# A change to a kernel

A Trainium2 kernel in raw Bass. Each change is traced through the code before it is run; then its result is given, and at the end why.

## The inputs

From the reference program:

~~~python
kernel_name = 'mk_prb_d1_jaxref_r2_d10c29'
_drawn_inputs = setup_inputs
def setup_inputs(seed: int=0):
    np.random.seed(seed)
    _w = jnp.asarray
    def _L0_attn_setup():
        import jax, jax.numpy as jnp
        import numpy as np
        B, S, D, H = (4, 1024, 512, 16)
        HD = D // H
        key = jax.random.key(seed)
        ks = jax.random.split(key, 5)
        s = 1.0 / np.sqrt(D)
        return {'x': jax.random.normal(ks[0], (B, S, D), dtype=jnp.float32), 'W_attn': jax.random.normal(ks[1], (D, 3 * D), dtype=jnp.float32) * s, 'b_attn': jnp.zeros((3 * D,), dtype=jnp.float32), 'W_proj': jax.random.normal(ks[2], (D, D), dtype=jnp.float32) * s, 'b_proj': jnp.zeros((D,), dtype=jnp.float32)}
    _L0_attn_in = _L0_attn_setup()
    def _L0_ffn_setup():
        import jax, jax.numpy as jnp
        import numpy as np
        BLOCK = 16
        _GRID = jnp.array([0.0, 0.5, 1.0, 1.5, 2.0, 3.0, 4.0, 6.0], dtype=jnp.float32)
        _MID = jnp.array([0.25, 0.75, 1.25, 1.75, 2.5, 3.5, 5.0], dtype=jnp.float32)
        def fp4_quant_dequant(x):
            shape = x.shape
            xb = x.reshape(shape[:-1] + (shape[-1] // BLOCK, BLOCK))
            scale = jnp.max(jnp.abs(xb), axis=-1, keepdims=True) / 6.0
            scale = jnp.maximum(scale, jnp.float32(1e-12))
            xn = xb / scale
            idx = jnp.searchsorted(_MID, jnp.abs(xn))
            q = _GRID[idx] * jnp.sign(xn) * scale
            return q.reshape(shape)
        def fp4_linear(x, w):
            xq = fp4_quant_dequant(x)
            wq = fp4_quant_dequant(w)
            return jnp.einsum('bsk,nk->bsn', xq, wq)
        key = jax.random.key(seed)
        k1, k2, k3, k4 = jax.random.split(key, 4)
        H, I = (512, 1408)
        x = jax.random.normal(k1, (4, 2048, H), dtype=jnp.float32)
        w_gate = jax.random.normal(k2, (I, H), dtype=jnp.float32) * 0.02
        w_up = jax.random.normal(k3, (I, H), dtype=jnp.float32) * 0.02
        w_down = jax.random.normal(k4, (H, I), dtype=jnp.float32) * 0.02
        return {'x': x, 'w_gate': w_gate, 'w_up': w_up, 'w_down': w_down}
    _L0_ffn_in = _L0_ffn_setup()
    _d = {'L0_attn_x': _L0_attn_in['x'], 'L0_attn_W_attn': _L0_attn_in['W_attn'], 'L0_attn_b_attn': _L0_attn_in['b_attn'], 'L0_attn_W_proj': _L0_attn_in['W_proj'], 'L0_attn_b_proj': _L0_attn_in['b_proj'], 'L0_ffn_w_gate': _L0_ffn_in['w_gate'], 'L0_ffn_w_up': _L0_ffn_in['w_up'], 'L0_ffn_w_down': _L0_ffn_in['w_down']}
    _x0 = _d['L0_attn_x']
    _d['L0_attn_x'] = jax.random.normal(jax.random.fold_in(jax.random.key(seed), 1), (8, 1024, 512), dtype=_x0.dtype)
    del _x0
    return _d
def setup_inputs(seed=0):
    import zlib
    import numpy as np
    out = dict(_drawn_inputs(seed))
    spreads = {'L0_attn_b_attn': (0.0, 0.1), 'L0_attn_b_proj': (0.0, 0.1)}
    factors = {}
    for name, (base, spread) in spreads.items():
        noise = np.random.default_rng([zlib.crc32(name.encode()), seed]).standard_normal(out[name].shape)
        drawn = base * np.exp(spread * noise) if base else spread * noise
        out[name] = jnp.asarray(drawn.astype(out[name].dtype))
    for name, factor in factors.items():
        out[name] = (out[name] * factor).astype(out[name].dtype)
    return out
~~~

## The kernel

This version passes the check below. Parts that the changes do not touch are left out, as marked.

~~~python
from contextlib import ExitStack
import concourse.bass as bass
from concourse import mybir
from concourse.alu_op_type import AluOpType as ALU
F32 = mybir.dt.float32
F16 = mybir.dt.float16
BF16 = mybir.dt.bfloat16
U32 = mybir.dt.uint32
ACT = mybir.ActivationFunctionType
AX = mybir.AxisListType
NEG = -3.0e38
D = 512
H = 16
HD = 32
T = 1024
NF = 1408
# ... lines 17 to 23 left out
        self.sem = sem
        self.val = None
        self.end = None
class Ring:
    def __init__(self, n, name="", free=()):
        self.free = [list(free) for _ in range(n)]
        self.held = [False] * n
        self.i = 0
# ... lines 32 to 37 stand in the diff
        assert not self.held[s], "ring " + self.name
        self.held[s] = True
        return s, list(self.free[s])
    def give(self, s, toks):
        self.held[s] = False
        self.free[s] = list(toks)
class Cost:
# ... lines 45 to 47 left out
    def size(ap):
        n = 1
# ... lines 50 to 62 stand in the diff
        return 109
# ... lines 64 to 80 stand in the diff
        return 68 + 1.04 * self.size(in_)
    def tensor_reduce(self, out, in_, axis, op, apply_absolute_value=False):
# ... lines 83 to 91 left out
    def memset(self, ap, v):
        return 68 + 0.5 * self.size(ap)
    def affine_select(self, out, in_, compare_op, fill, base, pattern, channel_multiplier):
# ... lines 95 to 100 stand in the diff
        self.prio, self.tok, self.before, self.ch = prio, tok, before, ch
        self.done = False
class Program:
    ENG = ("pe", "act", "dve", "pool", "sp")
# ... lines 105 to 111 left out
        self.now = -1e9
# ... lines 113 to 117 left out
    def sem(self, name):
        self.sems.append(Sem(self.ctx, self.nc, name))
        return self.sems[-1]
    def at(self, t, fn):
        self.k += 1
        key = (-max(t, self.now), -self.k)
        lo, hi = 0, len(self.plan)
        while lo < hi:
            mid = (lo + hi) // 2
            if self.plan[mid][0] < key:
                lo = mid + 1
            else:
                hi = mid
        self.plan.insert(lo, (key, fn))
    def stream(self, items):
        it = iter(items)
        def step(cur):
            if cur is None:
                return
            t, ready, fn = cur
            if self.now < t:
                self.at(t, lambda: step(cur))
            elif not ready():
                self.late += 1
                assert self.late < 400000, "a stream never gets ready"
                self.at(self.now + 0.02, lambda: step(cur))
            else:
                fn()
                self.at(self.now, lambda: step(next(it, None)))
        step(next(it, None))
# ... lines 148 to 153 left out
    def put(self, eng, fn, waits=(), sem=None, n=1, ch=None):
        ch = sem if ch is None else ch
        assert ch is not None
        tok = None
        if sem is not None:
            tok = Tok(sem)
            sem.last = tok
        self.k += 1
        op = Op(fn, list(waits), sem, n, fn(self.cost[eng]), (self.now + self.dt, self.k), tok, self.step.get(eng), ch)
        self.step[eng] = op
        self.chains[eng].setdefault(ch, []).append(op)
        return tok
    def order(self):
        heads = {e: {c: 0 for c in self.chains[e]} for e in self.ENG}
        free = {e: 0.0 for e in self.ENG}
# ... lines 169 to 171 left out
        while left:
# ... lines 173 to 195 left out
            if op.sem is not None:
                op.sem.n += op.n
                op.tok.val = op.sem.n
# ... lines 199 to 208 left out
    def play(self, eng, e):
        seen = {}
        for op in self.q[eng]:
            for w in op.waits:
                if seen.get(w.sem, 0) < w.val:
# ... lines 214 to 216 left out
            if op.sem is not None:
                ins.then_inc(op.sem.h, op.n)
# ... lines 219 to 243 left out
LS = 2.65
DPV = 0.36
QS = 16.0
# ... lines 247 to 252 stand in the diff
def ffn_phase(nc, pr, mem, bank, top, a0, ident, cvec, scl, stat, scr, scw, xf, of, NB):
    at, put, sem = pr.at, pr.put, pr.sem
    NT = 8 * NB
    ended = [q.last for q in pr.sems if q.last is not None]
    top[0] = a0
# ... lines 258 to 260 left out
    xs = mem([2, D], F32)
    xtb = mem([2, D], BF16)
    xT = mem([2, 2, 4, 128], F16)
    sg = mem([2, NF], F32)
# ... lines 265 to 270 stand in the diff
    hm = mem([2, 4, 88], F32)
    fs = mem([4, 4], F32)
    s_w = [sem(f"f_w{i}") for i in range(3)]
# ... lines 274 to 294 stand in the diff
    def pe(ch, fn, w, s):
        return put("pe", fn, w, s, ch="f_" + ch)
    def on(eng, s):
        return lambda fn, w=(): put(eng, fn, w, s)
    act_silu, act_abs, act_hi = on("act", s_as), on("act", s_ab), on("act", s_ah)
    dve_x, dve_h, dve_q, dve_lo, dve_out = (on("dve", q) for q in (s_dx, s_dh, s_dq, s_dl, s_do))
# ... lines 301 to 311 left out
    def x_chain(i, t0):
# ... lines 313 to 341 left out
        def o7():
# ... lines 343 to 345 left out
            d["q"] = pool_x(lambda e: e.tensor_tensor(blk(xs[:, s]), blk(xs[:, s]), bc(xm[:, s, 3]), ALU.mult), [t])
        for n, o in enumerate((o0, o1, o2, o3, o4, o5, o6, o7)):
            at(t0 + (0.0, 0.05, 0.1, 0.13, 0.16, 0.24, 0.28, 0.34)[n], o)
# ... lines 349 to 368 stand in the diff
        w_ = wu if up else wg
        def one(m):
# ... lines 371 to 399 left out
    def h_chain(i, t0):
# ... lines 401 to 434 left out
        def o7():
            h_ = d["hh"]
            t = dve_q(lambda e: e.scalar_tensor_tensor(hh[:, h_], htb[:, p], KQ, hh[:, h_], ALU.max, ALU.subtract),
                    [d["t"]])
            d["q"] = pool_q(lambda e: e.tensor_tensor(blk(hh[:, h_]), blk(hh[:, h_]), bc(hm[:, p, 3]), ALU.mult),
# ... lines 440 to 467 stand in the diff
        s = d["r1"]
        t = put("sp", lambda e: e.dma_start(r1[:, s], scr[128 * i:128 * i + 128, :]), w + ended, s_r[s], 16)
        d["rl"] = pool_r(lambda e: e.tensor_tensor(r1[:, s], r1[:, s], cvec, ALU.add), [t])
    def down(i):
        d = st[i]
        def one(m):
            if m == 0:
                d["db"], d["dw"] = dr.take()
            b = d["db"]
# ... lines 477 to 483 stand in the diff
                    o_, ow = ro_r.take()
                    s = d["r1"]
                    td = dve_out(lambda e: e.scalar_tensor_tensor(ro[:, o_], bank(DB[b]), fs[:, i % 4, 3:4], r1[:, s],
                                                              ALU.mult, ALU.add), [tp, d["rl"]] + ow)
                    d["fin"] = td
                    dr.give(b, [td])
                    r1_r.give(s, [td])
                    ro_r.give(o_, [put("sp", lambda e: e.dma_start(of[128 * i:128 * i + 128, :], ro[:, o_]), [td],
                                       s_o[o_], 16)])
# ... lines 493 to 530 stand in the diff
    ctx = ExitStack()
    with ctx:
# ... lines 533 to 539 stand in the diff
        def mem(free, dt, base=None):
            n = 1
            for f in free:
                n *= f
            size = n * (2 if dt in (F16, BF16) else 4)
            off = top[0] if base is None else base
            if base is None:
                top[0] += (size + 31) // 32 * 32
                assert top[0] <= 207 * 1024, top[0]
            v = arena[:, off // 4:(off + size + 3) // 4]
            if dt != F32:
                v = v.bitcast(dt)
            if len(free) == 2:
                v = v.rearrange("p (a b) -> p a b", a=free[0])
            elif len(free) == 3:
                v = v.rearrange("p (a b c) -> p a b c", a=free[0], b=free[1])
            elif len(free) == 4:
                v = v.rearrange("p (a b c d) -> p a b c d", a=free[0], b=free[1], c=free[2])
            return v
        def bank(i, w=512, o=0):
            return ps[:, i * 512 + o:i * 512 + o + w]
        xf = x.rearrange("b t d -> (b t) d")
        of = out.rearrange("b t d -> (b t) d")
        dst_r1 = scr if ffn else of
        ident = mem([128], F32)
        cvec = mem([D], F32)
        scl = mem([64], F32)
# ... lines 567 to 575 left out
        xh = mem([3, 4, 512], F16)
        xl = mem([3, 4, 512], F16)
        raw = mem([2, 2, 1024], F16)
# ... lines 579 to 594 stand in the diff
        expo = mem([4], F32)
        bqk = mem([8], F32)
        R = mem([2, 16, 2], F32)
# ... lines 598 to 602 left out
        mm = mem([2, 128], F16)
        ol = mem([2, 4, 32], F32)
        uu = ol
        rc = mem([2, 4], F32)
# ... lines 607 to 613 stand in the diff
        WDT = 2.8 if NB > 1 else 0.2
        s_cst = sem("cst")
# ... lines 616 to 635 stand in the diff
                          sem=s_wld[k], n=16))
        tpw = put("sp", lambda e: e.dma_start(wpst, W_proj.rearrange("(k p) n -> p k n", p=128)), sem=s_pld, n=16)
        for dst, src in ((bl[0:12, :], b_attn.rearrange("(c p) -> c p", p=128)),
                         (bpb, b_proj.partition_broadcast(128))):
            tb = put("sp", lambda e, d=dst, s=src: e.dma_start(d, s), sem=s_bld, n=16)
        def pool_c(fn, w=()):
            return put("pool", fn, w, s_cst)
# ... lines 643 to 647 left out
        c3 = pool_c(lambda e: e.memset(maskb, 0.0))
        pool_c(lambda e: e.memset(expo, -0.5))
# ... lines 650 to 658 stand in the diff
                                         pattern=[[0, 1]], channel_multiplier=1), [c7])
        pool_c(lambda e: e.affine_select(out=be, in_=be, compare_op=ALU.is_ge, fill=0.0, base=-16,
                                         pattern=[[0, 1]], channel_multiplier=1), [c8])
        c5 = pool_c(lambda e: e.affine_select(out=identb, in_=identb, compare_op=ALU.not_equal, fill=1.0, base=0,
                                              pattern=[[-1, 128]], channel_multiplier=1), [c1])
        c6 = pool_c(lambda e: e.affine_select(out=maskw[:, 384:512], in_=maskw[:, 384:512], compare_op=ALU.is_ge,
                                              fill=NEG, base=0, pattern=[[-1, 128]], channel_multiplier=1), [c2])
        t_cst = pool_c(lambda e: e.affine_select(out=maskb, in_=maskb, compare_op=ALU.is_ge, fill=NEG, base=0,
# ... lines 667 to 672 stand in the diff
                     [tw[k]], s_sa)
            t_wq.append(dv(lambda e, k=k: e.scalar_tensor_tensor(wql[:, k, 0:1024], wst[:, k, 0:1024], QS,
                                                                 wqh[:, k, 0:1024], ALU.mult, ALU.subtract), [ta]))
        tp = put("pe", lambda e: e.transpose(bank(1)[:, 0:12], bl[0:12, :], ident[0:12, 0:12]), [tb, t_cst], s_sp)
# ... lines 677 to 712 left out
        t_bvb = s_su.last
        for k in range(4):
# ... lines 715 to 723 stand in the diff
        s_xn = sem("x_norm")
        s_g = sem("g_full")
        s_hi = sem("hi_act")
        s_lo = sem("lo_dve")
        s_stk = [[sem(f"stack_{n}{i}") for i in range(NST)] for n in "qk"]
        s_mrw = [sem(f"mrow{i}") for i in range(NST // 2)]
# ... lines 730 to 735 left out
        s_pf = sem("p_f32")
        s_pl = sem("p_lo")
# ... lines 738 to 755 stand in the diff
        v_ready = {}
        jobs = []
        run = {"cur": None, "i": 0, "on": False, "k": 0}
        def job(t, steps, early=0.0, ready=lambda: True):
            def submit():
                run["k"] += 1
                jobs.append((t - early, run["k"], steps, ready))
                if not run["on"]:
                    run["on"] = True
                    tick()
            at(t, submit)
# ... lines 767 to 786 left out
        def x_half(b, hf, t0):
# ... lines 788 to 820 left out
            def norm(j):
                s, _ = slots[j]
                i = 8 * b + 4 * hf + j
# ... lines 824 to 850 stand in the diff
            yield t0 - 0.55, yes, aggr
            yield t0 - 0.5, yes, eps
            for i, f in enumerate((n1, n2, n3, n4)):
# ... lines 854 to 874 stand in the diff
            def ev(which, hf, g, tg):
                o = slice(512 * hf, 512 * hf + 512)
# ... lines 877 to 882 left out
                def lo():
# ... lines 884 to 887 left out
                    if g4 == 3 and which == 1:
                        xt_ring.give(xt_of[b, hf][0], [tg, v_ready[b, 1]])
                    if hf == 1:
# ... lines 891 to 898 stand in the diff
                            for row, part in enumerate(((0, 1, 0), (0, 0, 1))[which]):
                                tk = put("sp", lambda e, sl=sl, row=row, part=part, j=j, dst=dst: e.dma_start(
# ... lines 901 to 905 left out
                        raw_free[which] = toks
                at(pr.now + 0.08, lo)
# ... lines 908 to 914 stand in the diff
                    if n == 0 and tp == 0:
                        vp_of[b, hv] = vp_ring.take()
                    tt = 2 * tp + j
                    xt, _ = xt_of[b, tt // 4]
                    xx = xl if p == 2 else xh
                    ww = wql if p == 1 else wqh
                    o = 128 * (tt % 4)
                    c = 1024 + 256 * hv
# ... lines 923 to 929 stand in the diff
                        src = bank(GB[g]).rearrange("p (h c) -> p h c", c=32)
                        ta = put("act", lambda e: e.activation(dst[:, :, 0:32], src, ACT.Copy), [tg] + vw, s_hi)
                        def lo():
                            tl = put("dve", lambda e: e.tensor_tensor(dst[:, :, 33:65], src, dst[:, :, 0:32],
                                                                      ALU.subtract), [ta], s_lo)
                            g_ring.give(g, [tl])
                            v_ready[b, hv] = tl
                        at(pr.now + 0.08, lo)
# ... lines 938 to 944 stand in the diff
            w = w + [q_ready[hh, 0], q_ready[hh, 1]]
            for n, (t, k0, wd, col, diag, r) in enumerate(S_UNITS[i]):
                last = n == len(S_UNITS[i]) - 1
                tg = put("pe", lambda e, t=t, k0=k0, wd=wd, col=col, n=n: e.matmul(
# ... lines 949 to 964 left out
        def m_chain(pair, tk):
# ... lines 966 to 971 left out
            def tr():
                st["b"] = s_ring.take()
                b_, w = st["b"]
                st["t"] = put("pe", lambda e: e.transpose(bank(SB[b_])[0:32, 0:128],
                                                          mr[:, par].rearrange("p a b -> p (a b)"), ident),
                              w + [st["r"]], s_mt, ch="s")
                m_free[par] = [st["t"]]
# ... lines 979 to 987 left out
            def m2():
                sl = st["s"]
                t2 = put("dve", lambda e: e.scalar_tensor_tensor(mm[0:32, sl, :], ma[0:32, :], al[0:32, 0:1],
# ... lines 991 to 1005 left out
        pp = {}
# ... lines 1007 to 1066 left out
        def o_evac(hh, ob, tg):
# ... lines 1068 to 1081 left out
            def mul():
                tm = put("dve", lambda e: e.tensor_tensor(yt[:, ys, :, 32 * j:32 * j + 32], uu[:, s],
                                                          rc[:, s].unsqueeze(2).to_broadcast([128, 4, 32]), ALU.mult),
# ... lines 1085 to 1109 stand in the diff
                s, w = xr_ring.take()
                row = b * T + 128 * t
                st["x", t] = (s, put("sp", lambda e: e.dma_start(xr[:, s, :], xf[row:row + 128, :]), w, s_xrl[s], 16))
            def mm_one(t, g4, p, n):
                def f(g, gw):
# ... lines 1115 to 1119 left out
                    if n == 11:
                        if t % 4 == 3:
                            proj_done[b, t // 4] = tg
                        if t < 7:
# ... lines 1124 to 1138 stand in the diff
            for t in range(8):
                job(t0 + 0.02 * t, [(216, mm_one(t, n // 3, n % 3, n)) for n in range(12)],
                    ready=lambda t=t: (b, 3, t // 4) in yT_ready)
# ... lines 1142 to 1146 left out
        pr.stream(x_stream())
        pr.stream((hh + (i + 0.5) / 9, lambda hh=hh: s_ring.ok() and (hh, 1) in q_ready,
# ... lines 1149 to 1155 stand in the diff
        s_wp = sem("w_pool")
        s_wa = sem("w_act")
        s_wt = sem("w_pe")
        s_wo = [sem(f"wo{i}") for i in range(2)]
        wring = Ring(2, "wf")
        wo_ring = Ring(1, "wo")
# ... lines 1162 to 1169 left out
        yes = lambda: True
# ... lines 1171 to 1217 left out
        def w_chunk(t0, m, w, r, c, cw):
            if True:
# ... lines 1220 to 1259 left out
                def o7():
                    s_ = st["s"]
                    t = put("dve", lambda e: e.scalar_tensor_tensor(wf[:, s_, 0:cw], wtb[:, s_, 0:cw], KQ,
                                                                    wf[:, s_, 0:cw], ALU.max, ALU.subtract),
                            [st["t"]], s_wd)
# ... lines 1265 to 1293 stand in the diff
        if ffn:
            pr.stream(w_max(0.0, 0.2))
# ... lines 1296 to 1332 left out
def kernel(**inputs):
# ... lines 1334 to 1339 left out
    for name in _INS:
        a = _np.ascontiguousarray(inputs[name])
        arrays[f"in_{name}_dram"] = a
        args.append(nc.dram_tensor(f"in_{name}_dram", a.shape, _mybir.dt.from_np(a.dtype), kind="ExternalInput").ap())
    for i, (shape, dtype) in enumerate(_OUTS):
        dt = _mybir.dt.from_np(_np.dtype(dtype))
        args.append(nc.dram_tensor(f"out_{i}_dram", shape, dt, kind="ExternalOutput").ap())
# ... lines 1347 to 1350 left out
~~~

## The check

Each version is built for the chip and then run in the instruction-level simulator with its race detector on. The run must end, and the outputs must be finite and agree with the reference within bounds. A version can fail by a data race, a semaphore race, a deadlock, NaN or inf, wrong values, a read of memory that it has not written, or a refusal by the build. The simulator fills memory that was never written with NaN and refuses most reads of bytes that still belong to an earlier tile. The race detector takes semaphore waits and drains, with what follows from them, as order. Queue order serves between TensorE's matmuls and transposes, except in the row-tile case below; on another engine it does not order a compute instruction's write after an earlier compute instruction's read, whatever the distance. It also counts as data races, when nothing orders them, two engines on one PSUM bank and 32-partition quadrant, reads included; two matmuls from different row tiles of one tiling mode into one bank and quadrant; and two Pool instructions in which different Q7 cores both read or both write the same 16 partitions, the cores being counted from each operand's start partition. A wait on an engine's compute instruction covers its earlier compute instructions. Most reads of SBUF or PSUM bytes last written under another tensor's name are refused, padding included.

## Change 1, to the kernel above

~~~diff
--- before.py
+++ after.py
@@ -32,6 +32,8 @@
         self.name = name
     def ok(self):
         return not self.held[self.i % len(self.free)]
+    def room(self, n):
+        return not any(self.held[(self.i + j) % len(self.free)] for j in range(n))
     def take(self):
         s = self.i % len(self.free)
         self.i += 1
@@ -50,13 +52,16 @@
         for d in ap.shape[1:]:
             n *= d
         return n
-    def elem(self, out, ins, two=False):
+    def elem(self, out, ins, two=False, scalars=()):
         n = self.size(out)
         if self.eng == "pool":
-            return 110 + (1.9 if two else 1.0) * n
+            if two and len(ins[1].shape) == 3 and len(out.shape) == 3:
+                return 147 + 1.67 * n
+            return 47 + ((2.3 if ins[1].dtype == F32 else 2.08) if two else 1.0) * n
+        t = 68 + 61 * sum(not isinstance(a, (int, float, type(None))) for a in scalars)
         if not two and all(a.space != "PSUM" for a in ins):
-            return 68 + 0.52 * n
-        return 68 + 1.04 * n
+            return t + 0.52 * n
+        return t + 1.04 * n
     def matmul(self, out, lhsT, rhs, start=True, stop=True, skip_group_check=False):
         return max(self.size(out) * 0.42, 25) * (4 if lhsT.dtype == F32 else 1)
     def transpose(self, out, in_, identity):
@@ -64,17 +69,19 @@
     def activation(self, out, in_, func, bias=0.0, scale=1.0):
         t = 50 + 0.833 * self.size(out)
         if in_.space != "PSUM":
-            t += 93
+            t += 44
         for a in (bias, scale):
             if not isinstance(a, (int, float)):
                 t += 93
         return t
     def tensor_tensor(self, out, in0, in1, op):
+        if op == ALU.pow:
+            return 958
         return self.elem(out, (in0, in1), True)
     def scalar_tensor_tensor(self, out, in0, scalar, in1, op0, op1):
-        return self.elem(out, (in0, in1), True)
+        return self.elem(out, (in0, in1), True, (scalar,))
     def tensor_scalar(self, out, in0, s1, s2, op0, op1=None):
-        return self.elem(out, (in0,))
+        return self.elem(out, (in0,), False, (s1, s2))
     def tensor_copy(self, out, in_):
         return self.elem(out, (in_,))
     def reduce_max(self, out, in_, axis):
@@ -95,6 +102,8 @@
         return 110 + self.size(out)
     def dma_start(self, out, in_):
         return 650
+    def dma_start_transpose(self, out, in_):
+        return 700
 class Op:
     def __init__(self, fn, waits, sem, n, ns, prio, tok, before, ch):
         self.fn, self.waits, self.sem, self.n, self.ns = fn, waits, sem, n, ns
@@ -247,6 +256,11 @@
 SC = HD ** -0.5 / (QS * QS)
 PB = 6.931471805599453
 NST = 12
+NPF = 4
+NPP = 5
+NYT = 2
+NTC = 3
+NXR = 3
 RATE = 6100.0
 KQ = 2.0 ** 22 + 2.0 ** 15
 NUDGE = -(1.0 - 2.0 ** -23)
@@ -265,6 +279,8 @@
     hh = mem([3, NF], F32)
     htb = mem([2, NF], BF16)
     hT = mem([2, 2, 11, 128], F16)
+    xc = mem([2, 2, D], F16)
+    hc = mem([2, 2, NF], F16)
     r1 = mem([2, D], F32)
     ro = mem([2, D], F32)
     xm = mem([2, 4, 32], F32)
@@ -274,21 +290,23 @@
     s_x = [sem(f"f_x{i}") for i in range(2)]
     s_r = [sem(f"f_r{i}") for i in range(2)]
     s_o = [sem(f"f_o{i}") for i in range(2)]
-    s_pg, s_pt, s_pd = sem("f_pe_gu"), sem("f_pe_tr"), sem("f_pe_down")
+    s_pg, s_pd = sem("f_pe_gu"), sem("f_pe_down")
+    s_xT = [sem(f"f_xT{i}") for i in range(2)]
+    s_hT = [sem(f"f_hT{i}") for i in range(2)]
     s_as, s_ab, s_ah = sem("f_act_silu"), sem("f_act_abs"), sem("f_act_hi")
     s_dx, s_dh, s_dq, s_dl, s_do = (sem("f_dve_" + n) for n in ("x", "h", "hq", "lo", "out"))
     s_px, s_pq, s_pr = sem("f_pool_x"), sem("f_pool_h"), sem("f_pool_r")
     for i, dst in enumerate((wg, wu, wd)):
         for p in range(2):
-            put("sp", lambda e, dst=dst, p=p, i=i: e.dma_start(dst[:, p].rearrange("p k n -> p (k n)"), scw[i, p]),
-                ended, s_w[i], 16)
+            src = scw[i, p].rearrange("(n k) -> n k", k=NF if i == 2 else D)
+            put("sp", lambda e, dst=dst, p=p, src=src: e.dma_start_transpose(dst[:, p], src), ended, s_w[i], 16)
     t_w = [q.last for q in s_w]
-    gr, tr, dr = Ring(4, "fG"), Ring(2, "fT"), Ring(2, "fD")
-    for r in (gr, tr, dr):
+    gr, dr = Ring(6, "fG"), Ring(2, "fD")
+    for r in (gr, dr):
         r.free = [list(ended) for _ in r.free]
-    GB, TB, DB = (0, 1, 2, 3), (4, 5), (6, 7)
-    xs_r, xT_r, sg_r, hh_r, hT_r, r1_r, ro_r = (Ring(n) for n in (2, 2, 2, 3, 2, 2, 2))
-    for r in (xs_r, xT_r, sg_r, hh_r, hT_r, r1_r, ro_r):
+    GB, DB = (0, 1, 2, 3, 4, 5), (6, 7)
+    xs_r, xT_r, sg_r, hh_r, hT_r, r1_r, ro_r, xc_r, hc_r = (Ring(n) for n in (2, 2, 2, 3, 2, 2, 2, 2, 2))
+    for r in (xs_r, xT_r, sg_r, hh_r, hT_r, r1_r, ro_r, xc_r, hc_r):
         r.free = [list(ended) for _ in r.free]
     CH = ((0, 512), (512, 512), (1024, 384))
     st = [dict() for _ in range(NT + 2)]
@@ -349,20 +367,17 @@
     def x_tr(i):
         d = st[i]
         s = d["xs"]
-        b, w = tr.take()
-        bk = bank(TB[b])
-        for k in range(4):
-            tp = pe("tr", lambda e, k=k: e.transpose(bk[:, 128 * k:128 * k + 128], xs[:, s, 128 * k:128 * k + 128], ident),
-                    w + [d["q"]], s_pt if k == 3 else None)
-        xs_r.give(s, [tp])
+        c, cw = xc_r.take()
+        ta = act_hi(lambda e: e.activation(xc[:, c, 0], xs[:, s], ACT.Copy), [d["q"]] + cw)
+        tl = dve_lo(lambda e: e.tensor_tensor(xc[:, c, 1], xs[:, s], xc[:, c, 0], ALU.subtract), [ta])
+        xs_r.give(s, [tl])
         d["xT"], w = xT_r.take()
         x_ = d["xT"]
-        src = bk.rearrange("p (k t) -> p k t", k=4)
-        ta = act_hi(lambda e: e.activation(xT[:, x_, 0], src, ACT.Copy), [tp] + w)
-        def lo():
-            d["xr"] = dve_lo(lambda e: e.tensor_tensor(xT[:, x_, 1], src, xT[:, x_, 0], ALU.subtract), [ta])
-            tr.give(b, [d["xr"]])
-        at(pr.now + 0.03, lo)
+        for p in range(2):
+            td = put("sp", lambda e, p=p: e.dma_start_transpose(xT[:, x_, p], xc[:, c, p]), [(ta, tl)[p]] + w,
+                     s_xT[x_], 16)
+        xc_r.give(c, [td])
+        d["xr"] = td
     def gu(i, c, up):
         d = st[i]
         o, n = CH[c]
@@ -440,28 +455,20 @@
                           [t, d["t4"]])
         for n, o in enumerate((o1, o2, o3, o4, o5, o6, o7)):
             at(t0 + (0.04, 0.12, 0.15, 0.2, 0.32, 0.38, 0.45)[n], o)
-    def h_tr(i, c):
+    def h_tr(i):
         d = st[i]
         h_ = d["hh"]
-        b, w = tr.take()
-        bk = bank(TB[b])
-        k0, n = ((0, 4), (4, 4), (8, 3))[c]
-        for k in range(n):
-            tp = pe("tr", lambda e, k=k: e.transpose(bk[:, 128 * k:128 * k + 128],
-                                               hh[:, h_, 128 * (k0 + k):128 * (k0 + k) + 128], ident),
-                    w + [d["q"]], s_pt if k == n - 1 else None)
-        if c == 0:
-            d["hT"], d["hTw"] = hT_r.take()
-        if c == 2:
-            hh_r.give(h_, [tp])
+        c, cw = hc_r.take()
+        ta = act_hi(lambda e: e.activation(hc[:, c, 0], hh[:, h_], ACT.Copy), [d["q"]] + cw)
+        tl = dve_lo(lambda e: e.tensor_tensor(hc[:, c, 1], hh[:, h_], hc[:, c, 0], ALU.subtract), [ta])
+        hh_r.give(h_, [tl])
+        d["hT"], w = hT_r.take()
         x_ = d["hT"]
-        src = bk[:, 0:128 * n].rearrange("p (k t) -> p k t", t=128)
-        ta = act_hi(lambda e: e.activation(hT[:, x_, 0, k0:k0 + n], src, ACT.Copy), [tp] + d["hTw"])
-        def lo():
-            d["hr", c] = dve_lo(lambda e: e.tensor_tensor(hT[:, x_, 1, k0:k0 + n], src, hT[:, x_, 0, k0:k0 + n],
-                                                       ALU.subtract), [ta])
-            tr.give(b, [d["hr", c]])
-        at(pr.now + 0.03, lo)
+        for p in range(2):
+            td = put("sp", lambda e, p=p: e.dma_start_transpose(hT[:, x_, p], hc[:, c, p]), [(ta, tl)[p]] + w,
+                     s_hT[x_], 16)
+        hc_r.give(c, [td])
+        d["hr"] = td
     def r_load(i):
         d = st[i]
         d["r1"], w = r1_r.take()
@@ -477,7 +484,7 @@
             k, p = m // 3, m % 3
             a, ww = ((0, 0), (0, 1), (1, 0))[p]
             tp = pe("down", lambda e: e.matmul(bank(DB[b]), hT[:, d["hT"], a, k], wd[:, ww, k, :], start=m == 0,
-                                       stop=m == 32), d["dw"] + [d["hr", min(k // 4, 2)], t_w[2]], s_pd if m == 32 else None)
+                                       stop=m == 32), d["dw"] + [d["hr"], t_w[2]], s_pd if m == 32 else None)
             if m == 32:
                 hT_r.give(d["hT"], [tp])
                 def fin():
@@ -493,38 +500,27 @@
                 at(pr.now + 0.02, fin)
         return [lambda m=m: one(m) for m in range(33)]
     base = pr.now + 2.0
-    for i in range(-1, NT + 1):
+    for i in range(-1, NT + 2):
         seq = []
-        if 0 <= i < NT:
-            for c in range(2):
-                seq += [(216, f) for f in gu(i, c, 0)] + [(216, f) for f in gu(i, c, 1)]
-            if i >= 1:
-                seq.append((436, lambda i=i: h_tr(i - 1, 0)))
-            seq += [(162, f) for f in gu(i, 2, 0)]
-            if i >= 1:
-                seq.append((436, lambda i=i: h_tr(i - 1, 1)))
-            seq += [(162, f) for f in gu(i, 2, 1)]
-        else:
-            seq.append((10368, lambda: None))
-            if i >= 1:
-                seq += [(436, lambda i=i: h_tr(i - 1, 0)), (2000, lambda i=i: h_tr(i - 1, 1))]
-            seq.append((1500, lambda: None))
-        if i >= 1:
-            seq.append((327, lambda i=i: h_tr(i - 1, 2)))
-        if i + 1 < NT:
-            seq.append((436, lambda i=i: x_tr(i + 1)))
-        if i >= 1:
-            seq += [(216, f) for f in down(i - 1)]
-        tot = 23000.0
+        for c in range(3):
+            for up in range(2):
+                if 0 <= i < NT:
+                    seq += [(0.42 * CH[c][1], f) for f in gu(i, c, up)]
+                else:
+                    seq.append((5.0 * CH[c][1], lambda: None))
+        if i >= 2:
+            seq += [(216, f) for f in down(i - 2)]
         acc = 0.0
         for ns, f in seq:
+            at(base + i + acc / 21500.0, f)
             acc += ns
-            at(base + i + acc / tot, f)
         if i + 1 < NT:
             x_chain(i + 1, base + i)
+            at(base + i + 0.5, lambda i=i: x_tr(i + 1))
         if 0 <= i < NT:
             h_chain(i, base + i + 0.64)
-            at(base + i + 1.2, lambda i=i: r_load(i))
+            at(base + i + 1.3, lambda i=i: h_tr(i))
+            at(base + i + 1.5, lambda i=i: r_load(i))
     pr.run()
     pr.final += s_o
 def build(nc, x, W_attn, b_attn, W_proj, b_proj, w_gate, w_up, w_down, out, NB=8, ffn=True):
@@ -533,7 +529,7 @@
         arena = ctx.enter_context(nc.sbuf_tensor("arena", [128, 207 * 256], F32))
         ps = ctx.enter_context(nc.psum_tensor("ps", [128, 4096], F32))
         scr = nc.dram_tensor("scr_r1", [NB * T, D], F32, kind="Internal").ap()
-        scw = nc.dram_tensor("scr_w", [3, 2, 128, 5632], F16, kind="Internal").ap()
+        scw = nc.dram_tensor("scr_w", [3, 2, D * NF], F16, kind="Internal").ap()
         pr = Program(ctx, nc)
         at, put, sem = pr.at, pr.put, pr.sem
         top = [0]
@@ -579,16 +575,17 @@
         stq0 = top[0]
         stq = mem([NST, 1024], F16)
         stk = mem([NST, 1024], F16)
+        vp0 = top[0]
         vp = mem([3, 8, 8 * 65], F16)
-        pf = mem([4, 512], F32)
-        ph = mem([6, 512], F16)
-        pl = mem([6, 512], F16)
-        yt = mem([3, 4, 128], F32)
+        pf = mem([NPF, 512], F32)
+        ph = mem([NPP, 512], F16)
+        pl = mem([NPP, 512], F16)
+        yt = mem([NYT, 4, 128], F32)
+        tc = mem([NTC, 2, 512], F16)
         yh = mem([4, 1024], F16)
         yl = mem([4, 1024], F16)
         xs = mem([4, 512], F32)
-        xr = mem([2, 512], F32)
-        ro = mem([2, 512], F32)
+        xr = mem([NXR, 512], F32)
         bst = mem([4, 6], F32)
         mv = mem([4, 2], F32)
         rs = mem([4, 4], F32)
@@ -607,7 +604,7 @@
         wf = mem([2, 256], F32)
         wtb = mem([2, 256], BF16)
         wo0 = top[0]
-        wo = mem([1, 2, 2, 128], F16)
+        wo = mem([1, 2, 256], F16)
         wsm = mem([2, 4, 16], F32)
         wam = mem([3, 24], F32, wo0)
         one3 = mem([128], F32, wo0 + 512)
@@ -616,20 +613,22 @@
         s_wld = [sem(f"wld{i}") for i in range(4)]
         s_pld = sem("pld")
         s_bld = sem("bld")
+        s_one = sem("ones_ready")
+        s_crow = sem("const_rows")
         s_su = sem("setup_dve")
         s_sa = sem("setup_act")
         s_sp = sem("setup_pe")
-        wst = mem([4, 1536], F32, stq0)
-        wpst = mem([4, 512], F32, stq0 + 24576)
-        bv = mem([4], F32, stq0 + 32768)
-        bvb = mem([4, 128], F32, stq0 + 33024)
-        bpb = mem([512], F32, stq0 + 36864)
-        am = mem([8], F32, stq0 + 40960)
-        am4 = mem([2, 4], F32, stq0 + 41216)
-        mx = mem([8], F32, stq0 + 41472)
-        dg = mem([8], F32, stq0 + 41728)
-        ones = mem([128], F32, stq0 + 41984)
-        bl = mem([128], F32, stq0 + 43008)
+        wst = mem([4, 1536], F32, vp0)
+        wpst = mem([4, 512], F32, vp0 + 24576)
+        bv = mem([4], F32, vp0 + 32768)
+        bvb = mem([4, 128], F32, vp0 + 33024)
+        bpb = mem([512], F32, vp0 + 36864)
+        am = mem([8], F32, vp0 + 40960)
+        am4 = mem([2, 4], F32, vp0 + 41216)
+        mx = mem([8], F32, vp0 + 41472)
+        dg = mem([8], F32, vp0 + 41728)
+        ones = mem([128], F32, vp0 + 41984)
+        bl = mem([128], F32, vp0 + 43008)
         tw = []
         for k in range(4):
             tw.append(put("sp", lambda e, k=k: e.dma_start(wst[:, k, :], W_attn[128 * k:128 * k + 128, :]),
@@ -650,9 +649,6 @@
         pool_c(lambda e: e.memset(ones, 1.0))
         pool_c(lambda e: e.memset(one3, 1.0))
         pool_c(lambda e: e.memset(R, NEG))
-        for j in range(3):
-            v = vp[:, j].rearrange("p t (h c) -> p (t h) c", c=65)[:, :, 32:33]
-            pool_c(lambda e, v=v: e.memset(v, 1.0))
         c4 = pool_c(lambda e: e.affine_select(out=ident, in_=ident, compare_op=ALU.not_equal, fill=1.0, base=0,
                                               pattern=[[-1, 128]], channel_multiplier=1), [c0])
         pool_c(lambda e: e.affine_select(out=al, in_=al, compare_op=ALU.is_ge, fill=1.0, base=-16,
@@ -667,6 +663,10 @@
                                                  pattern=[[1, 128]], channel_multiplier=-1), [c3])
         def dv(fn, w=()):
             return put("dve", fn, w, s_su)
+        tm = dv(lambda e: e.memset(yh[0:2, 0, :], -1.0))
+        tm = dv(lambda e: e.memset(yh[0:1, 0, :], 32768.0), [tm])
+        t_stk = put("sp", lambda e: e.dma_start(stk[96:98], yh[0:2, 0, :].unsqueeze(1).to_broadcast([2, NST, 1024])),
+                    [tm], s_crow, 16)
         t_wq = []
         for k in range(4):
             ta = put("act", lambda e, k=k: e.activation(wqh[:, k, 0:1024], wst[:, k, 0:1024], ACT.Copy, scale=QS),
@@ -715,9 +715,10 @@
             tp = put("pe", lambda e, k=k: e.matmul(bank(1), bvb[:, k, :], wpst[:, k, :], start=k == 0, stop=k == 3),
                      [t_bvb], s_sp)
         t_c = dv(lambda e: e.tensor_tensor(cvec, bank(1), bpb, ALU.add), [tp])
-        tm = dv(lambda e: e.memset(stk[96:98], -1.0), [t_c])
-        t_stk = dv(lambda e: e.memset(stk[96:97], 32768.0), [tm])
-        t_set = t_stk
+        t_one = []
+        for j in range(3):
+            v = vp[:, j].rearrange("p t (h c) -> p (t h) c", c=65)[:, :, 32:33]
+            t_one.append(put("pool", lambda e, v=v: e.memset(v, 1.0), [t_c, t_stk], s_one))
         s_xld = [sem(f"xld{i}") for i in range(4)]
         s_st = sem("x_stats")
         s_pw = sem("x_pow")
@@ -738,18 +739,22 @@
         s_pv = sem("pv_done")
         s_ol = sem("o_lo")
         s_oe = sem("o_evac")
-        s_xrl = [sem(f"xrl{i}") for i in range(2)]
-        s_ro = [sem(f"ro{i}") for i in range(2)]
+        s_xrl = [sem(f"xrl{i}") for i in range(NXR)]
+        s_ro = [sem(f"ro{i}") for i in range(NXR)]
+        s_tc = [sem(f"tc{i}") for i in range(NTC)]
         s_rd = sem("r_done")
         g_ring, s_ring, st_ring = Ring(2, "G"), Ring(2, "S"), Ring(2, "ST")
         GB, SB, TB, OB = (0, 1), (2, 3), (4, 5), (6, 7)
         g_ring.free = [[t_c], [t_c]]
         xs_ring, xt_ring, vp_ring, stack_ring = Ring(4, "xs"), Ring(3, "xt"), Ring(3, "vp"), Ring(NST, "stack")
-        stack_ring.free = [[t_set] for _ in range(NST)]
-        pf_ring, pp_ring, yt_ring = Ring(4, "pf"), Ring(6, "pp"), Ring(3, "yt")
+        pf_ring, pp_ring, yt_ring = Ring(NPF, "pf"), Ring(NPP, "pp"), Ring(NYT, "yt")
+        tc_ring = Ring(NTC, "tc")
+        stack_ring.free = [[t_stk] for _ in range(NST)]
+        for r in (vp_ring, pf_ring, pp_ring, yt_ring, tc_ring):
+            r.free = [[t_c, t_one[-1]] for _ in r.free]
         o_free = [[], []]
         raw_free = [[], []]
-        xr_ring, ro_ring, mm_ring = Ring(2, "xr"), Ring(2, "ro"), Ring(2, "mm")
+        xr_ring, mm_ring = Ring(NXR, "xr"), Ring(2, "mm")
         r_free = [[], []]
         proj_done = {}
         xt_of, vp_of, stack_of, q_ready, m_ready, yT_ready = {}, {}, {}, {}, {}, {}
@@ -824,27 +829,21 @@
                 tok["n", j] = put("dve", lambda e: e.tensor_scalar(xs[:, s, :], xs[:, s, :], stat[:, i, 0:1],
                                                                    stat[:, i, 1:2], ALU.subtract, ALU.mult),
                                   [tok["4"]], s_xn)
-            def trans(j, g, gw):
+            def split(j):
                 s, _ = slots[j]
                 if j == 0:
                     xt_of[b, hf] = xt_ring.take()
                 xt, xw = xt_of[b, hf]
-                for k in range(4):
-                    tg = put("pe", lambda e, k=k: e.transpose(bank(GB[g])[:, 128 * k:128 * k + 128],
-                                                              xs[:, s, 128 * k:128 * k + 128], ident),
-                             [tok["n", j]] + gw + [t_cst], s_g if k == 3 else None, ch="g")
-                xs_ring.give(s, [tg])
-                src = bank(GB[g]).rearrange("p (k t) -> p k t", k=4)
-                ta = put("act", lambda e: e.activation(xh[:, xt, :, 128 * j:128 * j + 128], src, ACT.Copy),
-                         [tg] + xw, s_hi)
-                def lo():
-                    tl = put("dve", lambda e: e.tensor_tensor(xl[:, xt, :, 128 * j:128 * j + 128], src,
-                                                              xh[:, xt, :, 128 * j:128 * j + 128], ALU.subtract),
-                             [ta], s_lo)
-                    g_ring.give(g, [tl])
-                    tok["x", j] = tl
-                    x_ready[b, hf] = tl
-                at(pr.now + 0.06, lo)
+                c, cw = tc_ring.take()
+                ta = put("act", lambda e: e.activation(tc[:, c, 0], xs[:, s, :], ACT.Copy), [tok["n", j]] + cw, s_hi)
+                tl = put("dve", lambda e: e.tensor_tensor(tc[:, c, 1], xs[:, s, :], tc[:, c, 0], ALU.subtract),
+                         [ta], s_lo)
+                xs_ring.give(s, [tl])
+                for p, dst in ((0, xh), (1, xl)):
+                    td = put("sp", lambda e, p=p, dst=dst: e.dma_start_transpose(
+                        dst[:, xt, :, 128 * j:128 * j + 128], tc[:, c, p]), [(ta, tl)[p]] + xw, s_tc[c], 16)
+                tc_ring.give(c, [td])
+                x_ready.setdefault((b, hf), []).append(td)
             yes = lambda: True
             for j in range(4):
                 yield t0 - 0.8 + 0.06 * j, yes, lambda j=j: stats(j)
@@ -854,21 +853,24 @@
                 yield t0 - 0.32 + 0.05 * i, yes, f
             for j in range(4):
                 yield t0 - 0.12 + 0.05 * j, yes, lambda j=j: norm(j)
-                yield t0 - 0.12 + 0.05 * j, yes, lambda j=j: job(t0 + 0.05 * j, [
-                    (436, lambda g, w: trans(j, g, w))], 3.0)
+                yield (t0 - 0.02 + 0.05 * j, lambda j=j: tc_ring.ok() and (j > 0 or xt_ring.ok()),
+                       lambda j=j: split(j))
         x_ready = {}
         xp = {"a": [], "m": []}
         def qk_group(b, g4, t0):
             st = {}
             def mm_one(which, hf, k, p, n):
                 def f(g, gw):
+                    if n == 0 and hf == 1 and which == 0:
+                        for j in range(4):
+                            stack_of[16 * b + 4 * g4 + j] = stack_ring.take()
                     xt, _ = xt_of[b, hf]
                     ww = wql if p == 2 else wqh
                     xx = xl if p == 1 else xh
                     c = 512 * which + 128 * g4
                     tg = put("pe", lambda e: e.matmul(bank(GB[g]), ww[:, k, c:c + 128], xx[:, xt, k, :],
                                                       start=n == 0, stop=n == 11),
-                             gw + [x_ready[b, hf], t_wq[-1]], s_g if n == 11 else None, ch="g")
+                             gw + x_ready[b, hf] + [t_wq[-1]], s_g if n == 11 else None, ch="g")
                     if n == 11:
                         ev(which, hf, g, tg)
                 return f
@@ -891,8 +893,6 @@
                         toks = []
                         for j in range(4):
                             hh = 16 * b + 4 * g4 + j
-                            if which == 0:
-                                stack_of[hh] = stack_ring.take()
                             sl, sw = stack_of[hh]
                             dst = (stq, stk)[which]
                             pr.dt = 0.1 * (3 * j)
@@ -908,7 +908,9 @@
             for hf in range(2):
                 for which in range(2):
                     job(t0 + 0.02 * (2 * hf + which),
-                        [(216, mm_one(which, hf, n // 3, n % 3, n)) for n in range(12)])
+                        [(216, mm_one(which, hf, n // 3, n % 3, n)) for n in range(12)],
+                        ready=lambda hf=hf, which=which: len(x_ready.get((b, hf), ())) == 4 and (
+                            hf == 0 or (stack_ring.room(4) if which == 0 else 16 * b + 4 * g4 in stack_of)))
         def v_half(b, hv, t0):
             def mm_one(tp, j, k, p, n):
                 def f(g, gw):
@@ -923,7 +925,7 @@
                     tg = put("pe", lambda e: e.matmul(bank(GB[g], 256, 256 * j), xx[:, xt, k, o:o + 128],
                                                       ww[:, k, c:c + 256], start=n == 0, stop=n == 23,
                                                       skip_group_check=True),
-                             gw + [x_ready[b, tt // 4], t_wv], s_g if n == 23 else None, ch="g")
+                             gw + x_ready[b, tt // 4] + [t_wv], s_g if n == 23 else None, ch="g")
                     if n == 23:
                         sl, vw = vp_of[b, hv]
                         dst = vp[:, sl, 2 * tp:2 * tp + 2, :].rearrange("p t (h c) -> p (t h) c", c=65)
@@ -938,7 +940,7 @@
                 return f
             for tp in range(4):
                 job(t0 + 0.02 * tp, [(108, mm_one(tp, n // 12, n // 3 % 4, n % 3, n)) for n in range(24)],
-                    ready=lambda tp=tp: (b, hv) in vp_of or vp_ring.ok())
+                    ready=lambda tp=tp: ((b, hv) in vp_of or vp_ring.ok()) and len(x_ready.get((b, tp // 2), ())) == 4)
         def s_unit(hh, i):
             sl = stack_of[hh][0]
             b_, w = s_ring.take()
@@ -1085,25 +1087,24 @@
                          [st["r"]] + (yw if j == 0 else []), s_oe)
                 u_free[s] = [tm]
                 if j == 3:
-                    job(pr.now + 0.1, [(436, lambda g, w: y_tr(b, g4, ob, tm, g, w))], 3.0,
-                        lambda: b == 0 or (b - 1, ob) in proj_done)
+                    pr.stream([(pr.now + 0.04, lambda: tc_ring.ok() and (b == 0 or (b - 1, ob) in proj_done),
+                                lambda: y_tr(b, g4, ob, tm))])
             at(pr.now + 0.06, add)
             at(pr.now + 0.14, mul)
         u_free = [[], []]
-        def y_tr(b, g4, ob, tm, g, gw):
+        def y_tr(b, g4, ob, tm):
             ys, _ = yt_of[b, g4, ob]
-            for n in range(4):
-                tg = put("pe", lambda e, n=n: e.transpose(bank(GB[g], 128, 128 * n), yt[:, ys, n, :], ident),
-                         gw + [tm], s_g if n == 3 else None, ch="g")
-            yt_ring.give(ys, [tg])
-            o = slice(512 * ob, 512 * ob + 512)
-            ta = put("act", lambda e: e.activation(yh[:, g4, o], bank(GB[g]), ACT.Copy), [tg] + ([proj_done[b - 1, ob]] if b else []), s_hi)
-            def lo():
-                tl = put("dve", lambda e: e.tensor_tensor(yl[:, g4, o], bank(GB[g]), yh[:, g4, o], ALU.subtract),
-                         [ta], s_lo)
-                g_ring.give(g, [tl])
-                yT_ready[b, g4, ob] = tl
-            at(pr.now + 0.06, lo)
+            c, cw = tc_ring.take()
+            src = yt[:, ys].rearrange("p a b -> p (a b)")
+            ta = put("act", lambda e: e.activation(tc[:, c, 0], src, ACT.Copy), [tm] + cw, s_hi)
+            tl = put("dve", lambda e: e.tensor_tensor(tc[:, c, 1], src, tc[:, c, 0], ALU.subtract), [ta], s_lo)
+            yt_ring.give(ys, [tl])
+            for p, dst in ((0, yh), (1, yl)):
+                v = dst[:, g4, 512 * ob:512 * ob + 512].rearrange("p (a b) -> p a b", a=4)
+                td = put("sp", lambda e, p=p, v=v: e.dma_start_transpose(v, tc[:, c, p]),
+                         [(ta, tl)[p]] + ([proj_done[b - 1, ob]] if b else []), s_tc[c], 16)
+            tc_ring.give(c, [td])
+            yT_ready[b, g4, ob] = td
         def proj(b, t0):
             st = {}
             def load(t):
@@ -1124,15 +1125,13 @@
                             load(t + 1)
                         def fin():
                             xsl, tx = st["x", t]
-                            o_, ow = ro_ring.take()
                             row = b * T + 128 * t
                             td = put("dve", lambda e: e.scalar_tensor_tensor(
-                                ro[:, o_, :], bank(GB[g]), scl[:, 6:7], xr[:, xsl, :], ALU.mult, ALU.add),
-                                [tg, tx] + ow, s_rd)
+                                xr[:, xsl, :], bank(GB[g]), scl[:, 6:7], xr[:, xsl, :], ALU.mult, ALU.add),
+                                [tg, tx], s_rd)
                             g_ring.give(g, [td])
-                            xr_ring.give(xsl, [td])
-                            ro_ring.give(o_, [put("sp", lambda e: e.dma_start(dst_r1[row:row + 128, :], ro[:, o_, :]),
-                                                  [td], s_ro[o_], 16)])
+                            xr_ring.give(xsl, [put("sp", lambda e: e.dma_start(dst_r1[row:row + 128, :], xr[:, xsl, :]),
+                                                   [td], s_ro[xsl], 16)])
                         at(pr.now + 0.02, fin)
                 return f
             at(t0 - 0.3, lambda: load(0))
@@ -1149,7 +1148,7 @@
                    lambda hh=hh, i=i: s_unit(hh, i)) for hh, i in heads)
         pr.stream((hh + LS + (i + 0.2) / 9, lambda hh=hh: st_ring.ok() and pf_ring.ok() and pp_ring.ok() and hh in m_ready,
                    lambda hh=hh, i=i: st_unit(hh, i)) for hh, i in heads)
-        pr.stream((hh + LS + DPV + (i + 0.9) / 9, lambda hh=hh, i=i: (hh, i) in pp and (hh // 16, hh % 16 // 8) in v_ready and yt_ring.ok(),
+        pr.stream((hh + LS + DPV + (i + 0.9) / 9, lambda hh=hh, i=i: (hh, i) in pp and (hh // 16, hh % 16 // 8) in v_ready and (yt_ring.ok() or hh % 4 or i not in (2, 8)),
                    lambda hh=hh, i=i: pv_unit(hh, i)) for hh, i in heads)
         s_wf = [sem(f"wf{i}") for i in range(2)]
         s_wd = sem("w_dve")
@@ -1265,29 +1264,21 @@
                     st["v"] = put("pool", lambda e: e.tensor_tensor(blk(wf[:, s_, 0:cw]), blk(wf[:, s_, 0:cw]),
                                                                     bc(wsm[:, s_, 3, 0:nb]), ALU.mult), [t], s_wp)
                 def o8():
-                    job(pr.now, [(109 * nt, tr)], 0.0, wo_ring.ok)
-                def tr(g, gw):
+                    pr.stream([(pr.now + 0.2, wo_ring.ok, sp)])
+                def sp():
                     s_ = st["s"]
                     o_, ow = wo_ring.take()
-                    bk = bank(GB[g])
-                    for j in range(nt):
-                        tg = put("pe", lambda e, j=j: e.transpose(bk[:, 128 * j:128 * j + 128],
-                                                                  wf[:, s_, 128 * j:128 * j + 128], ident),
-                                 gw + [st["v"]], s_wt if j == nt - 1 else None, ch="g")
-                    wring.give(s_, [tg])
-                    src = bk[:, 0:cw].rearrange("p (a b) -> p a b", b=128)
-                    ta = put("act", lambda e: e.activation(wo[:, o_, 0, 0:nt], src, ACT.Copy), [tg] + ow, s_wa)
-                    def lo():
-                        tl = put("dve", lambda e: e.tensor_tensor(wo[:, o_, 1, 0:nt], src, wo[:, o_, 0, 0:nt],
-                                                                  ALU.subtract), [ta], s_wd)
-                        g_ring.give(g, [tl])
-                        for p in range(2):
-                            dst = scw[m, p].rearrange("p (k n) -> p k n", n=D if m == 2 else NF)[
-                                :, c // 128:c // 128 + nt, 128 * r:128 * r + 128]
-                            td = put("sp", lambda e, p=p, dst=dst: e.dma_start(dst, wo[:, o_, p, 0:nt]), [tl],
-                                     s_wo[o_], 16)
-                        wo_ring.give(o_, [td])
-                    at(pr.now + 0.06, lo)
+                    ta = put("act", lambda e: e.activation(wo[:, o_, 0, 0:cw], wf[:, s_, 0:cw], ACT.Copy),
+                             [st["v"]] + ow, s_wa)
+                    tl = put("dve", lambda e: e.tensor_tensor(wo[:, o_, 1, 0:cw], wf[:, s_, 0:cw], wo[:, o_, 0, 0:cw],
+                                                              ALU.subtract), [ta], s_wd)
+                    wring.give(s_, [tl])
+                    for p in range(2):
+                        dst = scw[m, p, 0:w.shape[0] * w.shape[1]].rearrange("(n k) -> n k", k=w.shape[1])[
+                            128 * r:128 * r + 128, c:c + cw]
+                        td = put("sp", lambda e, p=p, dst=dst: e.dma_start(dst, wo[:, o_, p, 0:cw]), [(ta, tl)[p]],
+                                 s_wo[o_], 16)
+                    wo_ring.give(o_, [td])
                 yield t0, lambda: wring.ok() and wst_["sc"] is not None, load
                 for n, o in enumerate((o1, o2, o3, o4, o5, o6, o7, o8)):
                     yield t0 + (0.3, 0.4, 0.5, 0.6, 0.9, 1.1, 1.3, 1.7)[n], yes, o
~~~

### Trace

**Step 1. Hunks in order.**
- `Ring.room(n)` is added. `Cost.elem`, `activation` and `tensor_tensor` get new numbers, and `dma_start_transpose` gets a cost.
- Constants NPF=4, NPP=5, NYT=2, NTC=3, NXR=3.
- FFN: buffers `xc` and `hc`, semaphores `s_xT` and `s_hT`. Weights load by transposing DMA. `gr` has 6 banks and the `tr` ring is gone. `x_tr` and `h_tr` use DMA. `down` runs two iterations late.
- `scw` becomes flat, [3,2,D*NF].
- Attention memory: `ph`, `pl` and `yt` shrink, `tc` is added, `xr` has 3 slots, `ro` is removed. `wo` is reshaped.
- Setup staging moves from `stq0` to `vp0`. Constant rows of `stk` come from a DMA out of `yh`. The ones column of `vp` is set after `t_c`.
- Rings get new initial tokens.
- `trans` becomes `split`. `x_ready` becomes a list. Stack slots are taken at the first matmul, and ready tests are added.
- `y_tr` runs on DMA, `proj` is in place in `xr`, the PV ready test changes, and `w_chunk` writes natural layout.

**Step 2. Space.** `ph` and `pl` give -1024 each, `yt` -2048, `tc` 3·2·512·2 = +6144, `xr` +2048, `ro` -4096. The sum is 0 bytes, so the attention total is unchanged. `wo` stays at 1024 bytes. FFN adds 4096 + 11264 = 15360. Its large printed tiles are about 60 KiB beside three 22528-byte weight tiles, far from 207 KiB unless `a0` is large.

**Step 3. Does the moved staging collide with something used early?** Offsets from `vp0`: `vp` 0–24960, `pf` to 33152, `ph` to 38272, `pl` to 43392, `yt` to 47488, `tc` to 53632, then `yh`. Staging ends with `bl` at 43008+512 = 43520, inside `yt`. `yh` lies outside it, so the early memsets of `yh` touch no staging. `for r in (vp_ring, pf_ring, pp_ring, yt_ring, tc_ring)` gives each slot `[t_c, t_one[-1]]`. `t_c` follows the last printed reads of `bvb`, `wpst` and `bpb`. The setup casts between are left out, but `t_c` sits last in the `s_su` chain.

**Step 4. Constant rows.** DVE writes -1.0 to `yh[0:2,0]`, then 32768 to row 0 with a wait on the first. Both values fit F16, and both writes start at partition 0. The DMA has source [2,12,1024] with a repeated middle dimension and destination `stk[96:98]`, also [2,12,1024]. A repeated source is legal. Stack slots start with `[t_stk]`, so the stack DMAs and then S matmuls follow it. Can a later transpose into `yh` overtake this DMA's read? It comes after PV, which comes after a stack that waited `t_stk`; the chain orders it.

**Step 5. Ones column.** Three Pool memsets wait `[t_c, t_stk]`. V evacuations wait `vw`, which holds `t_one[-1]`, and write columns 0:32 and 33:65. PV waits on V, so column 32 is written before its first read.

**Step 6. `split`.** For j=0, c=0: ACT writes `tc[:,0,0]`, DVE writes `tc[:,0,1]` after `ta`, and two transposes raise `s_tc[0]` to 32. Each waits its own producer plus `xw`. The token is 32, so it is met only when both have landed. j=3 reuses slot 0: its ACT waits the old token and its DMAs reach 64, so no wait is met by foreign increments. `xs_ring.give(s,[tl])` covers ACT's read, since `tl` waited `ta`.
`x_ready` holds all four tokens. The matmuls wait `x_ready[b, hf]` as a list, and the ready test demands length 4. That closes the half-loaded case.
Layout: [128 tokens, 512] into [128,4,128], which should put feature 128k+p at [p,k]. The Trainium skill's DMA page asks for 2-byte data, an SBUF destination, partitions a multiple of 16 and 32-byte alignment. F16, 128 partitions and steps of 256 bytes satisfy it. It also warns of two transposing streams; every transpose here is on `sp`, a single stream.

**Step 7. Stack slots taken early.** Could `take` assert? `room(4)` is tested for `which == 0`, and nobody else takes. The `which == 1` job needs the key in `stack_of`. Could group g+1, hf 0, overwrite `raw` while group g, hf 1, is blocked? That needs a whole group's delay in slot release; the picker and group times are left out. Twelve slots hold three groups, and the passing code took them unconditionally 12 matmuls later without an assert, so the block should be short at most.

**Step 8. `y_tr`.** `yt` flattened is (block, feature), and the destination view is [128,4,128], matching the old per-block transposes. The transposes wait `proj_done[b-1, ob]`, whose PE token covers earlier matmuls. `yT_ready` is the second DMA's token on the same semaphore, hence both. The wait in `proj.mm_one` is left out; the key carries g4.
With NYT=2, hh%4==0 takes slot 0 at i=2 and slot 1 at i=8; both stay held until hh%4==3. The new test checks `ok()` only at those units, so middle heads are not blocked. `tc_ring` is taken and given in one call, so it never stays held. Proj of b-1 does not need PV of b: no cycle.

**Step 9. `proj`.** DVE overwrites `xr` from itself, the store waits `td`, and the slot returns with the store's token. The next load waits it. At most two of three slots are held.

**Step 10. `w_chunk`.** ACT and DVE write the two halves of `wo`. Each DMA waits its producer and the slot waits 32. Destination rows 128r, columns c:c+cw of [n,k] are read back as [1408,512] or [512,1408], transposed to [128,4,1408] and [128,11,512]. The shapes agree, and `ended` includes `s_wo`.

**Step 11. FFN timing.** gu costs 24·0.42·1408 = 14193, its last matmul at 0.653 of an iteration against 0.658 before, so `h_chain` at 0.64+0.04 keeps its margin. `hT` of i is taken at i+1.3 and given at i+2.98; i+2 takes that slot at i+3.3. `r1`: taken i+1.5, given about i+3.00, next take i+3.5. `xT` i+1 is taken at i+0.5, while i-1 was given at i-0.35. The last down(NT-1) runs at i=NT+1, inside the range.
`fs[:, i % 4]` is read at i+3.0. If `h_chain(i+4)` rewrites it, that is at i+4.6, past `fin`; the writing lines are left out. Banks 0–5 and 6–7 are disjoint, and every ring starts with `ended`.

**Step 12. Weighing.** No certain fault appears. What remains is hidden: the job picker with `raw`, the `yT_ready` wait in `proj`, and the builder's handling of 3-D transposed outputs. The riskiest new access is matmuls reading `xh`/`xl` filled by eight separate DMAs, closed by `gw + x_ready[b, hf] + [t_wq[-1]]`. The forecast is a pass.

Verdict before the run: it passes the check (chance of passing: 75 in 100).

### Result

The version passed the check.

## Why change 1 passed

A near version failed with a data race:

~~~text
RaceCondition: Serialization hazard (Pool instruction with Q7 core 6 writing SBUF partitions 96-111 then Pool instruction with Q7 core 0 writing SBUF partitions 96-111): the earlier instruction is Pool instruction #14 and engine Pool is only synchronized with Pool instructions through #4 when the current instruction issues; two Q7 cores both reading, or both writing, the same 16 SBUF partitions at the same time can corrupt data and hang the Pool engine (seen on trn2 hardware). Make the Pool engine wait for the earlier instruction's completion before it issues the current one.
Earlier instruction:
[cut]
~~~

From that version to this one:

~~~diff
--- before.py
+++ after.py
@@ -615,4 +615,5 @@
         s_bld = sem("bld")
         s_one = sem("ones_ready")
+        s_crow = sem("const_rows")
         s_su = sem("setup_dve")
         s_sa = sem("setup_act")
@@ -649,5 +650,4 @@
         pool_c(lambda e: e.memset(one3, 1.0))
         pool_c(lambda e: e.memset(R, NEG))
-        tm = pool_c(lambda e: e.memset(stk[96:98], -1.0))
         c4 = pool_c(lambda e: e.affine_select(out=ident, in_=ident, compare_op=ALU.not_equal, fill=1.0, base=0,
                                               pattern=[[-1, 128]], channel_multiplier=1), [c0])
@@ -660,9 +660,12 @@
         c6 = pool_c(lambda e: e.affine_select(out=maskw[:, 384:512], in_=maskw[:, 384:512], compare_op=ALU.is_ge,
                                               fill=NEG, base=0, pattern=[[-1, 128]], channel_multiplier=1), [c2])
-        pool_c(lambda e: e.memset(stk[96:97], 32768.0), [tm])
         t_cst = pool_c(lambda e: e.affine_select(out=maskb, in_=maskb, compare_op=ALU.is_ge, fill=NEG, base=0,
                                                  pattern=[[1, 128]], channel_multiplier=-1), [c3])
         def dv(fn, w=()):
             return put("dve", fn, w, s_su)
+        tm = dv(lambda e: e.memset(yh[0:2, 0, :], -1.0))
+        tm = dv(lambda e: e.memset(yh[0:1, 0, :], 32768.0), [tm])
+        t_stk = put("sp", lambda e: e.dma_start(stk[96:98], yh[0:2, 0, :].unsqueeze(1).to_broadcast([2, NST, 1024])),
+                    [tm], s_crow, 16)
         t_wq = []
         for k in range(4):
@@ -716,5 +719,5 @@
         for j in range(3):
             v = vp[:, j].rearrange("p t (h c) -> p (t h) c", c=65)[:, :, 32:33]
-            t_one.append(put("pool", lambda e, v=v: e.memset(v, 1.0), [t_c], s_one))
+            t_one.append(put("pool", lambda e, v=v: e.memset(v, 1.0), [t_c, t_stk], s_one))
         s_xld = [sem(f"xld{i}") for i in range(4)]
         s_st = sem("x_stats")
@@ -747,4 +750,5 @@
         pf_ring, pp_ring, yt_ring = Ring(NPF, "pf"), Ring(NPP, "pp"), Ring(NYT, "yt")
         tc_ring = Ring(NTC, "tc")
+        stack_ring.free = [[t_stk] for _ in range(NST)]
         for r in (vp_ring, pf_ring, pp_ring, yt_ring, tc_ring):
             r.free = [[t_c, t_one[-1]] for _ in r.free]
~~~

The place most easily broken is the pair of constant rows of `stk`. Their final home starts at partition 96. In the near version Pool filled them itself, with `e.memset(stk[96:98], -1.0)` and `e.memset(stk[96:97], 32768.0)`, among memsets and selects that start at partition 0.

The message names core 6 writing partitions 96-111, then core 0 writing the same partitions, with nothing synchronising Pool past #4. The cores are counted from the operand's start partition. An operand starting at 96 therefore has core 0 on 96-111, while a full-height operand starting at 0 has core 6 there. The counting rule is the one stated under the check; the message gives the core numbers. The instruction starting at 96 is likely the first `stk` memset, following a full-height memset such as `e.memset(R, NEG)`; the message is cut.

The passing version takes Pool off these rows. DVE writes `yh[0:2, 0, :]`, then `yh[0:1, 0, :]` after `[tm]`, and `e.dma_start(stk[96:98], ...)` waits `[tm]` and carries both rows into all 12 slots. `stack_ring.free = [[t_stk] for _ in range(NST)]` holds the stacks' first users behind that DMA. The kernel before the change also used DVE for these rows, with `dv(lambda e: e.memset(stk[96:98], -1.0), [t_c])`, so the Pool hazard did not arise there.

On a chip. No chip run of this version is shown, and a pass in the simulator leaves that open.

The trace in hindsight. The forecast was right. Step 4 covers the rows at stake and orders them through `t_stk`, but it never asks which engine may write partition 96, so the Q7-core risk was not weighed.

Step 8 holds on the `yt` slots: `yt_ring.give(ys, [tl])` runs in `y_tr` per `ob`, and `y_tr` is queued only when `j == 3`, so each slot is given separately but neither before the group's last head.

Step 2 undercounts the FFN. Its large printed tiles, from `xs` to `ro` with `xc` and `hc` included, come to 78848 bytes, or 77 KiB; about 60 KiB fits only the tiles without the two new ones. The conclusion on space does not change.

Steps 7, 8 and 11 rested partly on left-out lines: the job picker, the `yT_ready` wait, and the writer of `fs`. The pass settles those doubts for the simulator, along with the three-dimensional transposed outputs.

To carry over. When constant fills are moved to Pool, or staging is rearranged around them, compare each Pool operand's start partition with its unsynchronised Pool neighbours: a start at 96 beside full-height operands starting at 0 puts two Q7 cores on the same 16 partitions.
